# A change to a kernel

A Trainium2 kernel in Tile for eight cores. Each change is traced through the code before it is run; then its result is given, and at the end why.

## The inputs

From the reference program:

~~~python
kernel_name = 'mk_conv_preact_d2_conv_nhwc128_6dbc7b'
~~~

The reference program's inputs, by name, type and shape, before any split over the cores:

~~~text
x: bfloat16 [1, 256, 256, 128]
L0_conv_mask: bfloat16 [1, 256, 256]
L0_conv_gamma: bfloat16 [128]
L0_conv_beta: bfloat16 [128]
L0_conv_Wq: bfloat16 [128, 256]
L0_conv_Wk: bfloat16 [128, 256]
L0_conv_Wv: bfloat16 [128, 256]
L0_conv_Wb: bfloat16 [128, 4]
L0_conv_Wu: bfloat16 [128, 256]
L0_conv_bu: bfloat16 [256]
L0_conv_Wo: bfloat16 [256, 128]
L0_conv_bo: bfloat16 [128]
L1_conv_w_in: bfloat16 [512, 128]
L1_conv_conv_w: bfloat16 [256, 1, 3, 3]
L1_conv_conv_b: bfloat16 [256]
L1_conv_x_proj_w: bfloat16 [4, 40, 256]
L1_conv_dt_w: bfloat16 [4, 256, 8]
L1_conv_dt_b: bfloat16 [4, 256]
L1_conv_A_logs: bfloat16 [1024, 16]
L1_conv_Ds: bfloat16 [1024]
L1_conv_ln_w: bfloat16 [256]
L1_conv_ln_b: bfloat16 [256]
L1_conv_w_out: bfloat16 [128, 256]
~~~

## The kernel

This version passes the check below. Parts that the changes do not touch are left out, as marked.

~~~python
import numpy as np
import concourse.bass as bass
from concourse import mybir
from concourse.kernels.custom_comms import mesh
bf = mybir.dt.bfloat16
f32 = mybir.dt.float32
i32 = mybir.dt.int32
OP = mybir.AluOpType
AF = mybir.ActivationFunctionType
AX = mybir.AxisListType
GROUPS = [list(range(8))]
PSUM = bass.MemoryType.PSUM
DRAM = bass.MemoryType.DRAM
def input_shard_spec():
    k8 = ("core_a", "core_b", "hbm")
    k4 = ("core_a", "core_b")
    return {
        "x": (None, k8, None, None),
        "L1_conv_x_proj_w": (k4, None, None),
        "L1_conv_dt_w": (k4, "hbm", None),
        "L1_conv_dt_b": (k4, "hbm"),
        "L1_conv_A_logs": (k8, None),
        "L1_conv_Ds": (k8,),
    }
def tile_plan():
# ... lines 26 to 32 left out
    for n, (a, b, turned) in enumerate(quads):
        t0 = (a, 15 - b) if turned else (a, b)
        A, B = t0
# ... lines 36 to 38 left out
    return tiles
def seen_as(j, k):
    if j < 28:
        return (j // 4) * 4 + ((j % 4) ^ k)
    if j < 30:
        return 28 + ((j - 28) ^ (k >> 1))
    return 30 + ((j - 30) ^ ((k & 1) ^ (k >> 1)))
def kernel(tc, ins, outs):
# ... lines 47 to 50 left out
    rev = pid // 4
    tiles = tile_plan()
    where = {t: (r, j) for r in range(8) for j, t in enumerate(tiles[r])}
# ... lines 54 to 67 left out
        for j, (A, B) in enumerate(tiles[r]):
            own_np[r, 3 * j : 3 * j + 3] = [16 * (B % 8), 16 * A, B // 8]
    own_d = nc.inline_tensor(own_np, name="own_table")
    xg = nc.dram_tensor("xg", [128, 256, 2, 128], bf)
    pb_all = nc.dram_tensor("pb_all", [8, 4, 8192], bf)
    ys = nc.dram_tensor("ys", [128, 8, 8192], bf)
    yr = nc.dram_tensor("yr", [128, 8, 8192], bf)
    fg = [nc.dram_tensor(f"fg{g}", [128, 8, 2048], bf) for g in range(4)]
    x_in = ins["x"]
    W = {n[3:] if n.startswith("L0_") else n[8:]: a for n, a in ins.items() if n != "x"}
    V, S, P, T = nc.vector, nc.scalar, nc.gpsimd, nc.tensor
    with tc.tile_pool(name="const", bufs=1) as cp:
        identf = cp.tile([128, 128], f32, name="identf")
        nc.sync.dma_start(identf[:], eye_d[:, :])
        ident = cp.tile([128, 128], bf, name="ident")
        V.tensor_copy(ident[:], identf[:])
        grp = cp.tile([128, 128], f32, name="grp")
        nc.sync.dma_start(grp[:], grp_d[:, :])
        mhalf = cp.tile([128, 64], f32, name="mhalf")
        V.memset(mhalf[:], -0.5)
        ones = cp.tile([128, 128], bf, name="ones")
        V.memset(ones[:], 1.0)
        onesf = cp.tile([128, 128], f32, name="onesf")
        V.memset(onesf[:], 1.0)
        ones256 = cp.tile([128, 128], bf, name="ones256")
        V.memset(ones256[:], 1.0 / 256.0)
        r2 = cp.tile([128, 1], f32, name="r2")
        b2 = cp.tile([128, 1], f32, name="b2")
        def group_norm_affine(pool, psum, blocks, rt, bt, eps, tag):
            gram = psum.tile([128, 512], f32, name="gram", tag="gram")
# ... lines 98 to 100 left out
            gsum = psum.tile([128, 512], f32, name="gsum", tag="gsum")
            for i, blk in enumerate(blocks):
                T.matmul(gsum[:, 0:1], blk, ones[:, 0:1], start=(i == 0), stop=(i == n - 1))
            st = pool.tile([128, 2], f32, name="st" + tag)
            dg = pool.tile([128, 128], f32, name="dg" + tag)
# ... lines 106 to 108 left out
            sg = pool.tile([128, 8, 2], f32, name="sg" + tag)
            mesh.tile_mesh_allgather_device(tc, sg[:], st[:], "R p f -> S p R f", replica_groups=GROUPS)
            tot = pool.tile([128, 2], f32, name="tot" + tag)
            V.reduce_sum(tot[:], sg[:].rearrange("p r f -> p f r"), axis=AX.X)
            mps = psum.tile([128, 512], f32, name="mps", tag="gsum")
            T.matmul(mps[:, 0:2], grp[:], tot[:], start=True, stop=True)
            mv = pool.tile([128, 2], f32, name="mv" + tag)
            V.tensor_copy(mv[:], mps[:, 0:2])
            sq = pool.tile([128, 1], f32, name="sq" + tag)
            V.tensor_tensor(sq[:], mv[:, 0:1], mv[:, 0:1], OP.mult)
            va = pool.tile([128, 1], f32, name="va" + tag)
            V.tensor_tensor(va[:], mv[:, 1:2], sq[:], OP.subtract)
            vb = pool.tile([128, 1], f32, name="vb" + tag)
# ... lines 122 to 124 left out
        with tc.tile_pool(name="l0", bufs=1) as lp, tc.tile_pool(name="l0w", bufs=2) as wp:
            xt = lp.tile([128, 64, 128], bf, name="xt")
# ... lines 127 to 131 left out
            wq = lp.tile([128, 256], bf, name="wq")
            wk = lp.tile([128, 256], bf, name="wk")
            wv = lp.tile([128, 256], bf, name="wv")
            wu = lp.tile([128, 256], bf, name="wu")
            wb = lp.tile([128, 4], bf, name="wb")
            wo = lp.tile([128, 2, 128], bf, name="wo")
# ... lines 138 to 140 left out
            bo = lp.tile([1, 128], bf, name="bo")
            nc.scalar.dma_start(bo[:], W["conv_bo"].rearrange("(o c) -> o c", o=1))
            small = lp.tile([128, 4], bf, name="small")
# ... lines 144 to 146 left out
            smallf = lp.tile([128, 4], f32, name="smallf")
            V.tensor_copy(smallf[:], small[:])
            hbu = lp.tile([128, 2], f32, name="hbu")
            V.tensor_scalar(hbu[:], smallf[:, 2:4], 0.5, None, OP.mult)
            mfull = lp.tile([128, 2, 256], bf, name="mfull")
            nc.scalar.dma_start(mfull[:], W["conv_mask"][0].rearrange("(b p) v -> p b v", p=128))
            mown = lp.tile([32, 256], bf, name="mown")
# ... lines 154 to 156 left out
            r1 = lp.tile([128, 1], f32, name="r1")
            b1 = lp.tile([128, 1], f32, name="b1")
            xnT = lp.tile([128, 8192], bf, name="xnT")
            bias = lp.tile([128, 2, 4, 256], bf, name="bias")
            mT = lp.tile([128, 32, 2], f32, name="mT")
            x2 = lp.tile([128, 64, 128], bf, name="x2")
            with tc.tile_pool(name="l0pa", bufs=1, space=PSUM) as pa:
                group_norm_affine(lp, pa, [xt[:, i, :] for i in range(64)], r1, b1, 1e-5, "a")
                rb = lp.tile([128, 128], bf, name="rb")
                bb = lp.tile([128, 128], bf, name="bb")
                for src, dst in ((r1, rb), (b1, bb)):
                    rw = wp.tile([128, 128], f32, name="rw")
                    V.tensor_scalar(rw[:], onesf[:], src[:], None, OP.mult)
                    rp = pa.tile([128, 512], f32, name="rp", tag="gsum")
                    T.matmul(rp[:, 0:128], rw[:], identf[:], start=True, stop=True)
                    V.tensor_copy(dst[:], rp[:, 0:128])
                for b in range(2):
                    mp = pa.tile([128, 512], f32, name="mp", tag="gram")
                    T.matmul(mp[:, 0:32], mown[:, 128 * b : 128 * b + 128], ident[0:32, 0:32], start=True, stop=True)
                    V.tensor_copy(mT[:, :, b], mp[:, 0:32])
                st6 = lp.tile([128, 64, 6], f32, name="st6")
                mv = lp.tile([128, 64, 2], f32, name="mv")
                for q in range(8):
                    sl = slice(8 * q, 8 * q + 8)
                    x1 = wp.tile([128, 8, 128], bf, name="x1")
                    V.tensor_tensor(x1[:], xt[:, sl, :], rb[:].unsqueeze(1).to_broadcast([128, 8, 128]), OP.mult)
                    x1b = wp.tile([128, 8, 128], bf, name="x1b")
# ... lines 184 to 187 left out
                    ve = wp.tile([128, 8], f32, name="ve")
                    V.tensor_scalar(ve[:], mv[:, sl, 1], 1e-5, None, OP.add)
                    rs = wp.tile([128, 8], f32, name="rs")
                    P.tensor_tensor(rs[:], ve[:], mhalf[:, 0:8], OP.pow)
                    nm = wp.tile([128, 8], f32, name="nm")
                    V.scalar_tensor_tensor(nm[:], mv[:, sl, 0], -1.0, rs[:], OP.mult, OP.mult)
                    xn = wp.tile([128, 8, 128], bf, name="xn")
                    for i in range(8):
                        V.tensor_scalar(xn[:, i, :], x1b[:, i, :], rs[:, i : i + 1], nm[:, i : i + 1], OP.mult, OP.add)
                    for hh in range(2):
                        tp = pa.tile([128, 512], bf, name="tp", tag="tp", bufs=2)
# ... lines 199 to 204 left out
                pbT = lp.tile([4, 8192], bf, name="pbT")
                for q in range(16):
                    pp = pa.tile([4, 512], f32, name="pp", tag="pp", bufs=2)
# ... lines 208 to 212 left out
                pbs = lp.tile([128, 2, 4, 256], bf, name="pbs")
# ... lines 214 to 218 left out
                mb = lp.tile([128, 2, 256], f32, name="mb")
# ... lines 220 to 226 left out
            with (
                tc.tile_pool(name="l0pb", bufs=1, space=PSUM) as pb,
                tc.tile_pool(name="l0r", bufs=3) as rp_,
            ):
                for row in range(32):
                    xr = xnT[:, 256 * row : 256 * row + 256]
                    qT = rp_.tile([128, 2, 256], bf, name="qT")
                    kT = rp_.tile([128, 2, 256], bf, name="kT")
                    vt = rp_.tile([128, 2, 256], bf, name="vt")
                    th = rp_.tile([128, 2, 256], bf, name="th")
                    for kind, w, dst in (("q", wq, qT), ("k", wk, kT), ("u", wu, th), ("v", wv, vt)):
                        pr = pb.tile([128, 2, 256], f32, name="pr", tag="pr", bufs=1)
# ... lines 239 to 252 left out
                    for qb in range(2):
                        sc = pb.tile([128, 4, 256], f32, name="sc", tag="sc", bufs=2)
# ... lines 255 to 265 left out
                        ngm = rp_.tile([128, 4], f32, name="ngm")
                        V.tensor_reduce(ngm[:], sc[:], axis=AX.X, op=OP.max, negate=True)
                        E = rp_.tile([128, 4, 256], bf, name="E")
                        sm = rp_.tile([128, 4], f32, name="sm")
# ... lines 270 to 273 left out
                        ri = rp_.tile([128, 4], f32, name="ri")
                        V.reciprocal(ri[:], sm[:])
                        En = rp_.tile([128, 4, 256], bf, name="En")
                        for h in range(4):
                            V.tensor_scalar(En[:, h, :], E[:, h, :], ri[:, h : h + 1], 0.5, OP.mult, OP.mult)
                        et = pb.tile([128, 8, 128], bf, name="et", tag="et", bufs=1)
# ... lines 280 to 282 left out
                        ets = rp_.tile([128, 8, 128], bf, name="ets")
# ... lines 284 to 287 left out
                        ov = pb.tile([128, 2, 128], f32, name="ov", tag="ov", bufs=1)
# ... lines 289 to 295 left out
                        og = rp_.tile([128, 2, 128], bf, name="og")
# ... lines 297 to 299 left out
                        fo = pb.tile([128, 128], f32, name="fo", tag="fo", bufs=1)
# ... lines 301 to 311 left out
            with tc.tile_pool(name="l0pc", bufs=1, space=PSUM) as pc:
                group_norm_affine(lp, pc, [x2[:, i, :] for i in range(64)], r2, b2, 1e-5, "b")
        with tc.tile_pool(name="l1c", bufs=1) as kp:
            sel = kp.tile([128, 4, 128], bf, name="sel")
            wc = kp.tile([128, 9, 256], bf, name="wc")
            wx = kp.tile([128, 2, 96], bf, name="wx")
            dtw = kp.tile([8, 128], bf, name="dtw")
            sv = kp.tile([128, 8], f32, name="sv")
            negA = kp.tile([128, 16], f32, name="negA")
            dsd = kp.tile([128, 128], bf, name="dsd")
            carry = kp.tile([128, 16], f32, name="carry")
            wz = kp.tile([128, 256], bf, name="wz")
            wout = kp.tile([128, 2, 128], bf, name="wout")
            lnw = kp.tile([128, 4], f32, name="lnw")
            V.memset(carry[:], 0.0)
            with (
                tc.tile_pool(name="pre", bufs=1) as qp,
                tc.tile_pool(name="prep", bufs=1, space=PSUM) as pq,
            ):
                self32 = qp.tile([128, 512], f32, name="self32")
                nc.sync.dma_start(self32[:], sel_d[bass.ds(kdir, 1), :, :].rearrange("o p f -> (o p) f"))
                V.tensor_copy(sel[:].rearrange("p a b -> p (a b)"), self32[:])
                wi = qp.tile([128, 2, 128], bf, name="wi")
                cwt = qp.tile([128, 2, 9], bf, name="cwt")
                cbt = qp.tile([128, 2], bf, name="cbt")
                xpw = qp.tile([40, 2, 128], bf, name="xpw")
# ... lines 338 to 346 left out
                cwv = qp.tile([128, 4, 18], f32, name="cwv")
# ... lines 348 to 356 left out
                cws = qp.tile([128, 18], f32, name="cws")
                nc.sync.dma_start(cws[:], cwv[:, bass.ds(kdir, 1), :].rearrange("p o t -> p (o t)"))
                V.tensor_copy(sv[:, 0:2], cbt[:])
                for hf in range(2):
                    for t in range(9):
                        ws = qp.tile([128, 128], bf, name="ws", bufs=2)
                        V.tensor_scalar(ws[:], wi[:, hf, :], cws[:, 9 * hf + t : 9 * hf + t + 1], None, OP.mult)
                        wps = pq.tile([128, 128], bf, name="wps", bufs=2)
# ... lines 365 to 367 left out
                for hf in range(2):
                    xps = pq.tile([128, 128], bf, name="wps", bufs=2)
                    T.transpose(xps[:, 0:40], xpw[:, hf, :], ident[0:40, 0:40])
                    V.tensor_copy(wx[:, hf, 0:8], xps[:, 0:8])
                    V.tensor_copy(wx[:, hf, 32:48], xps[:, 8:24])
                    V.tensor_copy(wx[:, hf, 64:80], xps[:, 24:40])
                dtl = qp.tile([128, 8], bf, name="dtl")
                nc.sync.dma_start(dtl[:], W["dt_w"][0])
                dps = pq.tile([128, 128], bf, name="wps", bufs=2)
                T.transpose(dps[0:8, :], dtl[:], ident[:])
                V.tensor_copy(dtw[:], dps[0:8, :])
                sb_ = qp.tile([128, 8], bf, name="sb_")
# ... lines 380 to 386 left out
                al = qp.tile([128, 16], bf, name="al")
                nc.sync.dma_start(al[:], W["A_logs"][:, :])
                ea = qp.tile([128, 16], f32, name="ea")
                S.activation(ea[:], al[:], AF.Exp)
                V.tensor_scalar(negA[:], ea[:], -1.0, None, OP.mult)
                wzl = qp.tile([128, 2, 128], bf, name="wzl")
                nc.sync.dma_start(wzl[:], W["w_in"][256:512, :].rearrange("(h d) c -> d h c", d=128))
                wol = qp.tile([128, 256], bf, name="wol")
                nc.sync.dma_start(wol[:], W["w_out"][:, :])
                for hf in range(2):
                    zps = pq.tile([128, 128], bf, name="wps", bufs=2)
                    T.transpose(zps[:], wzl[:, hf, :], ident[:])
                    V.tensor_copy(wz[:, 128 * hf : 128 * hf + 128], zps[:])
                    ops_ = pq.tile([128, 128], bf, name="wps", bufs=2)
                    T.transpose(ops_[:], wol[:, 128 * hf : 128 * hf + 128], ident[:])
                    V.tensor_copy(wout[:, hf, :], ops_[:])
            scan_phase(tc, nc, dict(
                xg=xg, ys=ys, sel=sel, wc=wc, wx=wx, dtw=dtw, sv=sv, negA=negA, dsd=dsd, carry=carry,
                ident=ident, ones=ones, r2=r2, b2=b2, rev=rev, where=where,
            ))
            mesh.tile_mesh_alltoall_device(tc, yr[:, :, :], ys[:, :, :], replica_groups=GROUPS)
            final_phase(tc, nc, dict(
                xg=xg, yr=yr, fg=fg, ident=ident, ones256=ones256, wz=wz, wout=wout, lnw=lnw, r2=r2, b2=b2,
                own_d=own_d, pid=pid, tiles=tiles, out=outs[0],
            ))
def scan_phase(tc, nc, e):
    V, S, P, T = nc.vector, nc.scalar, nc.gpsimd, nc.tensor
    xg, ys, sel, wc, wx, dtw, sv = e["xg"], e["ys"], e["sel"], e["wc"], e["wx"], e["dtw"], e["sv"]
    negA, dsd, carry, ident, ones = e["negA"], e["dsd"], e["carry"], e["ident"], e["ones"]
    r2, b2, rev, where = e["r2"], e["b2"], e["rev"], e["where"]
    NCH = 32
    with (
        tc.tile_pool(name="ld", bufs=2) as ld,
        tc.tile_pool(name="pad", bufs=3) as pdp,
        tc.tile_pool(name="chk", bufs=2) as ck,
        tc.tile_pool(name="tmp", bufs=1) as tm,
        tc.tile_pool(name="bc", bufs=3) as bcp,
        tc.tile_pool(name="nn", bufs=3) as nn,
        tc.tile_pool(name="rows", bufs=2, space=DRAM) as dr,
        tc.tile_pool(name="py", bufs=1, space=PSUM) as py,
        tc.tile_pool(name="pw", bufs=1, space=PSUM) as pw,
        tc.tile_pool(name="pp", bufs=2, space=PSUM) as pp,
    ):
        pads = {}
        def load_lines(g):
            xr = ld.tile([128, 8, 2, 128], bf, name="xr")
            xc = ld.tile([128, 8, 2, 128], bf, name="xc")
            nc.sync.dma_start(xr[:], xg[:, bass.ds(rev * (248 - 16 * g) + 8 * g, 8), :, :])
            f0, r0 = 8 * g, 248 - 8 * g
            p0 = rev * (r0 % 128 - f0 % 128) + f0 % 128
            bk = rev * (r0 // 128 - f0 // 128) + f0 // 128
            nc.sync.dma_start(
                xc[:], xg[bass.ds(p0, 8), :, bass.ds(bk, 1), :].rearrange("w (hb h) o c -> h w hb (o c)", hb=2)
            )
            pad = pdp.tile([128, 10, 258], bf, name="pad")
            pads[g] = pad
            P.memset(pad[:, :, 0:1], 0.0)
            P.memset(pad[:, :, 257:258], 0.0)
            for j0 in range(0, 8, 2):
                tp = pp.tile([128, 2, 2, 128], f32, name="tp", tag="pp")
                for jj in range(2):
                    for b in range(2):
                        j = j0 + jj
                        o = tp[:, jj, b, :]
                        T.matmul(o, xr[:, j, b, :], sel[:, 0, :], start=True, stop=False)
                        T.matmul(o, xr[:, 7 - j, 1 - b, :], sel[:, 1, :], start=False, stop=False)
                        T.matmul(o, xc[:, j, b, :], sel[:, 2, :], start=False, stop=False)
                        T.matmul(o, xc[:, 7 - j, 1 - b, :], sel[:, 3, :], start=False, stop=True)
                S.activation(
                    pad[:, 1 + j0 : 3 + j0, 1:257], tp[:].rearrange("p a b t -> p a (b t)"),
                    AF.Identity, bias=b2[:], scale=r2[:],
                )
            if g == 0:
                P.memset(pad[:, 0, :], 0.0)
            else:
                V.tensor_copy(pad[:, 0, :], pads[g - 1][:, 8, :])
                V.tensor_copy(pads[g - 1][:, 9, :], pad[:, 1, :])
            if g == NCH - 1:
                P.memset(pad[:, 9, :], 0.0)
        def prepare(i):
            pad = pads[i]
            xcv = ck.tile([128, 2, 2, 1024], bf, name="xcv")
            for s in range(4):
                for hf in range(2):
                    cps = pp.tile([128, 512], f32, name="cps", tag="pp")
                    for t in range(9):
                        lo, po = divmod(t, 3)
                        T.matmul(
                            cps[:].rearrange("p (a b) -> p a b", a=2), wc[:, t, 128 * hf : 128 * hf + 128],
                            pad[:, 2 * s + lo : 2 * s + lo + 2, po : po + 256], start=(t == 0), stop=(t == 8),
                        )
                    S.activation(
                        xcv[:, hf, :, 256 * s : 256 * s + 256], cps[:].rearrange("p (j e) -> p e j", e=2),
                        AF.Silu, bias=sv[:, hf : hf + 1],
                    )
            rw = ck.tile([96, 2048], bf, name="rw", bufs=1)
            for s in range(4):
                xps = pp.tile([96, 512], f32, name="xps", tag="pp")
                ee, c0 = divmod(512 * s, 1024)
                for hf in range(2):
                    T.matmul(xps[0:80, :], wx[:, hf, 0:80], xcv[:, hf, ee, c0 : c0 + 512], start=(hf == 0), stop=(hf == 1))
                S.copy(rw[0:80, 512 * s : 512 * s + 512], xps[0:80, :])
            bd = dr.tile([16, 2048], bf, name="bd")
            cd = dr.tile([16, 2048], bf, name="cd")
            nc.sync.dma_start(bd[:], rw[32:48, :])
            nc.sync.dma_start(cd[:], rw[64:80, :])
            c2 = tm.tile([48, 1024], bf, name="c2")
            nc.sync.dma_start(c2[32:48, :], rw[64:80, 0:1024])
            gg = tm.tile([48, 1024], bf, name="gg")
            V.tensor_tensor(gg[32:48, :], rw[32:48, 0:1024], c2[32:48, :], OP.mult)
            v = tm.tile([128, 2048], f32, name="v")
            for s in range(4):
                dps = pp.tile([128, 512], f32, name="dps", tag="pp")
                T.matmul(dps[:], dtw[:], rw[0:8, 512 * s : 512 * s + 512], start=True, stop=True)
                S.activation(v[:, 512 * s : 512 * s + 512], dps[:], AF.Identity, bias=sv[:, 2:3])
            ab = tm.tile([128, 2048], f32, name="ab")
            S.activation(ab[:], v[:], AF.Abs)
            S.activation(ab[:], ab[:], AF.Exp, scale=-1.0)
            S.activation(ab[:], ab[:], AF.Ln, bias=1.0)
            dl = ck.tile([128, 2, 1024], f32, name="dl")
            V.scalar_tensor_tensor(dl[:].rearrange("p a b -> p (a b)"), v[:], 0.0, ab[:], OP.max, OP.add)
            dl2 = ck.tile([128, 1024], f32, name="dl2")
            P.tensor_tensor(dl2[:], dl[:, 0, :], dl[:, 1, :], OP.add)
            dx = ck.tile([128, 2, 1024], bf, name="dx")
            V.tensor_tensor(dx[:], dl[:], xcv[:, 0], OP.mult)
            gdx = ck.tile([128, 1024], bf, name="gdx", bufs=1)
            for s in range(2):
                gps = pp.tile([128, 512], f32, name="gps", tag="pp")
                T.matmul(gps[:], ones[32:48, :], gg[32:48, 512 * s : 512 * s + 512], start=True, stop=True)
                V.tensor_tensor(gdx[:, 512 * s : 512 * s + 512], gps[:], dx[:, 0, 512 * s : 512 * s + 512], OP.mult)
            return dict(xcv=xcv, bd=bd, cd=cd, dl=dl, dl2=dl2, dx=dx, gdx=gdx)
        def scan_n(i, c, yp, n):
            bt = bcp.tile([128, 2, 1024], bf, name="bt")
            ct = bcp.tile([128, 2, 1024], bf, name="ct")
            nc.sync.dma_start(bt[:].rearrange("p a b -> p (a b)"), c["bd"][n, :].partition_broadcast(128))
            nc.sync.dma_start(ct[:].rearrange("p a b -> p (a b)"), c["cd"][n, :].partition_broadcast(128))
            u = nn.tile([128, 2, 1024], bf, name="u")
            V.tensor_tensor(u[:], c["dx"][:], bt[:], OP.mult)
            ea = nn.tile([128, 2, 1024], bf, name="ea")
            S.activation(ea[:], c["dl"][:], AF.Exp, scale=negA[:, n : n + 1])
            a2 = nn.tile([128, 1024], f32, name="a2")
            S.activation(a2[:], c["dl2"][:], AF.Exp, scale=negA[:, n : n + 1])
            vv = nn.tile([128, 1024], bf, name="vv")
            P.tensor_tensor(vv[:], ea[:, 1, :], u[:, 0, :], OP.mult)
            w = pw.tile([128, 1024], f32, name="w")
            for s in range(2):
                sl = slice(512 * s, 512 * s + 512)
                T.matmul(w[:, sl], ident[:], u[:, 1, sl], start=True, stop=False)
                T.matmul(w[:, sl], ident[:], vv[:, sl], start=False, stop=True)
            G = nn.tile([128, 2, 1028], bf, name="G")
            Gf = G[:].rearrange("p a b -> p (a b)")
            S.copy(Gf[:, 1027:1028], carry[:, n : n + 1])
            V.tensor_tensor_scan(Gf[:, 1028:2052], a2[:], w[:], carry[:, n : n + 1], OP.mult, OP.add)
            S.copy(carry[:, n : n + 1], Gf[:, 2051:2052])
            P.tensor_tensor(Gf[:, 0:1024], ea[:, 0, :], Gf[:, 1027:2051], OP.mult)
            cg = nn.tile([128, 2, 1024], bf, name="cg", bufs=2)
            V.tensor_tensor(cg[:], G[:, :, 0:1024], ct[:], OP.mult)
            for h in range(2):
                for s in range(2):
                    sl = slice(512 * s, 512 * s + 512)
                    T.matmul(yp[:, h, sl], ident[:], cg[:, h, sl], start=False, stop=(n == 15))
        def scan_chunk(i, c, between):
            yp = py.tile([128, 2, 1024], f32, name="yp")
            for h in range(2):
                for s in range(2):
                    sl = slice(512 * s, 512 * s + 512)
                    T.matmul(yp[:, h, sl], dsd[:], c["xcv"][:, 0, h, sl], start=True, stop=False)
            for s in range(2):
                sl = slice(512 * s, 512 * s + 512)
                T.matmul(yp[:, 0, sl], ident[:], c["gdx"][:, sl], start=False, stop=False)
            for n in range(16):
                scan_n(i, c, yp, n)
                between(n)
            yt = ck.tile([128, 16, 8, 16], bf, name="yt", bufs=1)
            yv = yt[:].rearrange("p B l (q e) -> p e l B q", e=2)
            for h in range(2):
                src = yp[:, h, :].rearrange("p (l B q) -> p l B q", l=8, B=16)
                for l in range(8):
                    S.copy(yv[:, h, l], src[:, l])
            for B in range(16):
                r, j = where[(i // 2, B)]
                o = j * 256 + (i % 2) * 128
                nc.sync.dma_start(ys[:, r, o : o + 128], yt[:, B].rearrange("p l q -> p (l q)"))
        load_lines(0)
        load_lines(1)
        nxt = prepare(0)
        for i in range(NCH):
            cur = nxt
            hold = {}
            def between(n):
                if n == 2 and i + 2 < NCH:
                    load_lines(i + 2)
                if n == 6 and i + 1 < NCH:
                    hold["c"] = prepare(i + 1)
            scan_chunk(i, cur, between)
            nxt = hold.get("c")
def final_phase(tc, nc, e):
    V, S, P, T = nc.vector, nc.scalar, nc.gpsimd, nc.tensor
    xg, yr, fg, ident, ones256 = e["xg"], e["yr"], e["fg"], e["ident"], e["ones256"]
    wz, wout, lnw, r2, b2 = e["wz"], e["wout"], e["lnw"], e["r2"], e["b2"]
    tiles, out, pid = e["tiles"], e["out"], e["pid"]
    with (
        tc.tile_pool(name="fin", bufs=1) as fp,
        tc.tile_pool(name="fyl", bufs=2) as fy,
        tc.tile_pool(name="fw", bufs=2) as fw,
        tc.tile_pool(name="fps", bufs=2, space=PSUM) as ps,
    ):
        xo = fp.tile([128, 4, 16, 128], bf, name="xo")
        tab = fp.tile([1, 96], i32, name="tab")
        nc.sync.dma_start(tab[:], e["own_d"][bass.ds(pid, 1), :])
        epsc = fp.tile([128, 1], f32, name="epsc")
# ... lines 598 to 607 left out
        zT = fp.tile([128, 2, 4, 16, 8, 16], bf, name="zT")
        for g in range(4):
            for w0 in range(0, 16, 4):
                tp = ps.tile([128, 512], bf, name="tp", tag="tp", bufs=1)
                for w in range(4):
                    T.transpose(tp[:, 128 * w : 128 * w + 128], xo[:, g, w0 + w, :], ident[:])
                xoT = fw.tile([128, 512], bf, name="xoT")
                S.activation(xoT[:], tp[:], AF.Identity, bias=b2[:], scale=r2[:])
                for hf in range(2):
                    zp = ps.tile([128, 512], f32, name="zp", tag="zp", bufs=1)
# ... lines 618 to 621 left out
        fin = fp.tile([128, 4, 16, 128], bf, name="fin")
        for g in range(4):
            yl = fy.tile([128, 8, 8, 256], bf, name="yl")
# ... lines 625 to 627 left out
            yz = fw.tile([128, 2, 16, 8, 16], bf, name="yz")
            for jp in range(4):
                yp = ps.tile([128, 2, 2, 256], f32, name="yp", tag="yp", bufs=1)
# ... lines 631 to 645 left out
                ysb = fw.tile([128, 2, 512], bf, name="ysb")
                S.copy(ysb[:], yp[:].rearrange("p f j t -> p f (j t)"))
                mp = ps.tile([128, 512], f32, name="mp", tag="mp", bufs=1)
                for hf in range(2):
                    T.matmul(mp[:], ones256[:], ysb[:, hf, :], start=(hf == 0), stop=(hf == 1))
                yc = fw.tile([128, 2, 512], bf, name="yc")
                for hf in range(2):
                    V.tensor_tensor(yc[:, hf, :], ysb[:, hf, :], mp[:], OP.subtract)
                sq = fw.tile([128, 2, 512], bf, name="sq")
                V.tensor_tensor(sq[:], yc[:], yc[:], OP.mult)
                vp = ps.tile([128, 512], f32, name="vp", tag="vp", bufs=1)
                for hf in range(2):
                    T.matmul(vp[:], ones256[:], sq[:, hf, :], start=(hf == 0), stop=(hf == 1))
                rs = fw.tile([128, 512], f32, name="rs")
                S.activation(rs[:], vp[:], AF.Ln, bias=epsc[:])
                S.activation(rs[:], rs[:], AF.Exp, scale=-0.5)
                yn = fw.tile([128, 2, 512], bf, name="yn")
# ... lines 663 to 673 left out
            for w0 in range(0, 16, 4):
                op = ps.tile([128, 4, 128], f32, name="op", tag="op", bufs=1)
# ... lines 676 to 686 left out
            for r in range(8):
                for jj in range(8):
                    A, B = tiles[r][8 * g + jj]
# ... lines 690 to 695 left out
~~~

## The check

Each version is built for the chip and then run in the instruction-level simulator with its race detector on. The run must end, and the outputs must be finite and agree with the reference within bounds. A version can fail by a data race, a semaphore race, a deadlock, NaN or inf, wrong values, a read of memory that it has not written, or a refusal by the build. The simulator fills memory that was never written with NaN and refuses most reads of bytes that still belong to an earlier tile. Tile gives a tile its slot at its first write; tiles of one tag take their slots in the order in which the code first writes them, while other ready work may be reordered; a deadlock over slots is found when the kernel is built. The race detector takes semaphore waits and drains, with what follows from them, as order. Queue order serves between TensorE's matmuls and transposes, except in the row-tile case below; on another engine it does not order a compute instruction's write after an earlier compute instruction's read, whatever the distance. It also counts as data races, when nothing orders them, two engines on one PSUM bank and 32-partition quadrant, reads included; two matmuls from different row tiles of one tiling mode into one bank and quadrant; and two Pool instructions in which different Q7 cores both read or both write the same 16 partitions, the cores being counted from each operand's start partition. A wait on an engine's compute instruction covers its earlier compute instructions. Most reads of SBUF or PSUM bytes last written under another tensor's name are refused, padding included.

## Change 1, to the kernel above

~~~diff
--- before.py
+++ after.py
@@ -319,11 +319,9 @@
             sv = kp.tile([128, 8], f32, name="sv")
             negA = kp.tile([128, 16], f32, name="negA")
             dsd = kp.tile([128, 128], bf, name="dsd")
-            carry = kp.tile([128, 16], f32, name="carry")
             wz = kp.tile([128, 256], bf, name="wz")
             wout = kp.tile([128, 2, 128], bf, name="wout")
             lnw = kp.tile([128, 4], f32, name="lnw")
-            V.memset(carry[:], 0.0)
             with (
                 tc.tile_pool(name="pre", bufs=1) as qp,
                 tc.tile_pool(name="prep", bufs=1, space=PSUM) as pq,
@@ -369,8 +367,8 @@
                     xps = pq.tile([128, 128], bf, name="wps", bufs=2)
                     T.transpose(xps[:, 0:40], xpw[:, hf, :], ident[0:40, 0:40])
                     V.tensor_copy(wx[:, hf, 0:8], xps[:, 0:8])
-                    V.tensor_copy(wx[:, hf, 32:48], xps[:, 8:24])
-                    V.tensor_copy(wx[:, hf, 64:80], xps[:, 24:40])
+                    V.tensor_copy(wx[:, hf, 48:64], xps[:, 8:24])
+                    V.tensor_copy(wx[:, hf, 32:48], xps[:, 24:40])
                 dtl = qp.tile([128, 8], bf, name="dtl")
                 nc.sync.dma_start(dtl[:], W["dt_w"][0])
                 dps = pq.tile([128, 128], bf, name="wps", bufs=2)
@@ -401,8 +399,8 @@
                     T.transpose(ops_[:], wol[:, 128 * hf : 128 * hf + 128], ident[:])
                     V.tensor_copy(wout[:, hf, :], ops_[:])
             scan_phase(tc, nc, dict(
-                xg=xg, ys=ys, sel=sel, wc=wc, wx=wx, dtw=dtw, sv=sv, negA=negA, dsd=dsd, carry=carry,
-                ident=ident, ones=ones, r2=r2, b2=b2, rev=rev, where=where,
+                xg=xg, ys=ys, sel=sel, wc=wc, wx=wx, dtw=dtw, sv=sv, negA=negA, dsd=dsd,
+                ident=ident, r2=r2, b2=b2, rev=rev, where=where,
             ))
             mesh.tile_mesh_alltoall_device(tc, yr[:, :, :], ys[:, :, :], replica_groups=GROUPS)
             final_phase(tc, nc, dict(
@@ -412,22 +410,41 @@
 def scan_phase(tc, nc, e):
     V, S, P, T = nc.vector, nc.scalar, nc.gpsimd, nc.tensor
     xg, ys, sel, wc, wx, dtw, sv = e["xg"], e["ys"], e["sel"], e["wc"], e["wx"], e["dtw"], e["sv"]
-    negA, dsd, carry, ident, ones = e["negA"], e["dsd"], e["carry"], e["ident"], e["ones"]
+    negA, dsd, ident = e["negA"], e["dsd"], e["ident"]
     r2, b2, rev, where = e["r2"], e["b2"], e["rev"], e["where"]
     NCH = 32
+    NU = NCH * 32
+    ET = mybir.EngineType
     with (
-        tc.tile_pool(name="ld", bufs=2) as ld,
-        tc.tile_pool(name="pad", bufs=3) as pdp,
+        tc.tile_pool(name="fix", bufs=1) as fx,
+        tc.tile_pool(name="ld", bufs=1) as ld,
+        tc.tile_pool(name="xcvp", bufs=3) as xp,
         tc.tile_pool(name="chk", bufs=2) as ck,
         tc.tile_pool(name="tmp", bufs=1) as tm,
-        tc.tile_pool(name="bc", bufs=3) as bcp,
-        tc.tile_pool(name="nn", bufs=3) as nn,
+        tc.tile_pool(name="eap", bufs=6) as ep,
+        tc.tile_pool(name="cgp", bufs=4) as gp,
         tc.tile_pool(name="rows", bufs=2, space=DRAM) as dr,
+        tc.tile_pool(name="pu", bufs=2, space=PSUM) as pu,
         tc.tile_pool(name="py", bufs=1, space=PSUM) as py,
-        tc.tile_pool(name="pw", bufs=1, space=PSUM) as pw,
-        tc.tile_pool(name="pp", bufs=2, space=PSUM) as pp,
+        tc.tile_pool(name="pc", bufs=1, space=PSUM) as pc,
+        tc.tile_pool(name="pp", bufs=1, space=PSUM) as pp,
     ):
-        pads = {}
+        pads = [fx.tile([128, 10, 258], bf, name=f"pad{i}") for i in range(2)]
+        for p_ in pads:
+            P.memset(p_[:], 0.0)
+        hs = [[fx.tile([128, 1028], bf, name=f"h{i}_{j}") for j in range(4)] for i in range(2)]
+        for t in hs[1]:
+            P.memset(t[:], 0.0)
+        eyes = fx.tile([128, 2, 32, 16], bf, name="eyes")
+        for g in range(4):
+            sl = slice(32 * g, 32 * g + 32)
+            V.tensor_copy(eyes[sl], ident[sl, sl].unsqueeze(1).unsqueeze(3).to_broadcast([32, 2, 32, 16]))
+        todo = {}
+        lines = {}
+        chunks = [dict() for _ in range(NCH)]
+        units = {}
+        def at(step, fn, first=False):
+            todo.setdefault(step, ([], []))[0 if first else 1].append(fn)
         def load_lines(g):
             xr = ld.tile([128, 8, 2, 128], bf, name="xr")
             xc = ld.tile([128, 8, 2, 128], bf, name="xc")
@@ -438,148 +455,240 @@
             nc.sync.dma_start(
                 xc[:], xg[bass.ds(p0, 8), :, bass.ds(bk, 1), :].rearrange("w (hb h) o c -> h w hb (o c)", hb=2)
             )
-            pad = pdp.tile([128, 10, 258], bf, name="pad")
-            pads[g] = pad
-            P.memset(pad[:, :, 0:1], 0.0)
-            P.memset(pad[:, :, 257:258], 0.0)
-            for j0 in range(0, 8, 2):
+            lines[g] = (xr, xc)
+        def light(step, pe, act):
+            hold = {}
+            def first():
+                hold["t"] = pe()
+            at(step, first)
+            at(step + 1, lambda: act(hold["t"]), first=True)
+        def orient(g, q):
+            def pe():
+                xr, xc = lines[g]
                 tp = pp.tile([128, 2, 2, 128], f32, name="tp", tag="pp")
                 for jj in range(2):
                     for b in range(2):
-                        j = j0 + jj
+                        j = 2 * q + jj
                         o = tp[:, jj, b, :]
                         T.matmul(o, xr[:, j, b, :], sel[:, 0, :], start=True, stop=False)
                         T.matmul(o, xr[:, 7 - j, 1 - b, :], sel[:, 1, :], start=False, stop=False)
                         T.matmul(o, xc[:, j, b, :], sel[:, 2, :], start=False, stop=False)
                         T.matmul(o, xc[:, 7 - j, 1 - b, :], sel[:, 3, :], start=False, stop=True)
+                return tp
+            def act(tp):
+                pad, prev = pads[g % 2], pads[(g + 1) % 2]
                 S.activation(
-                    pad[:, 1 + j0 : 3 + j0, 1:257], tp[:].rearrange("p a b t -> p a (b t)"),
+                    pad[:, 1 + 2 * q : 3 + 2 * q, 1:257], tp[:].rearrange("p a b t -> p a (b t)"),
                     AF.Identity, bias=b2[:], scale=r2[:],
                 )
-            if g == 0:
-                P.memset(pad[:, 0, :], 0.0)
-            else:
-                V.tensor_copy(pad[:, 0, :], pads[g - 1][:, 8, :])
-                V.tensor_copy(pads[g - 1][:, 9, :], pad[:, 1, :])
-            if g == NCH - 1:
-                P.memset(pad[:, 9, :], 0.0)
-        def prepare(i):
-            pad = pads[i]
-            xcv = ck.tile([128, 2, 2, 1024], bf, name="xcv")
-            for s in range(4):
-                for hf in range(2):
-                    cps = pp.tile([128, 512], f32, name="cps", tag="pp")
-                    for t in range(9):
-                        lo, po = divmod(t, 3)
+                if q == 0 and g > 0:
+                    V.tensor_copy(pad[:, 0, :], prev[:, 8, :])
+                    V.tensor_copy(prev[:, 9, :], pad[:, 1, :])
+                if q == 3 and g == NCH - 1:
+                    V.memset(pad[:, 9, :], 0.0)
+            return pe, act
+        def conv(c, grp, part):
+            s, hf = divmod(grp, 2)
+            ch = chunks[c]
+            if grp == 0 and part == 0:
+                ch["xcv"] = xp.tile([128, 2, 2048], bf, name="xcv")
+            if part == 0:
+                ch["cps"] = pc.tile([128, 512], f32, name="cps")
+            cps, pad = ch["cps"], pads[c % 2]
+            for t in ((0, 1, 2), (3, 4), (5, 6), (7, 8))[part]:
+                lo, po = divmod(t, 3)
+                T.matmul(
+                    cps[:].rearrange("p (a b) -> p a b", a=2), wc[:, t, 128 * hf : 128 * hf + 128],
+                    pad[:, 2 * s + lo : 2 * s + lo + 2, po : po + 256], start=(t == 0), stop=(t == 8),
+                )
+        def conv_out(c, grp):
+            s, hf = divmod(grp, 2)
+            ch = chunks[c]
+            S.activation(
+                ch["xcv"][:, hf, 512 * s : 512 * s + 512], ch["cps"][:], AF.Identity, bias=sv[:, hf : hf + 1]
+            )
+        def silu(c):
+            f = chunks[c]["xcv"][:].rearrange("p a b -> p (a b)")
+            for q in range(4):
+                S.activation(f[:, 1024 * q : 1024 * q + 1024], f[:, 1024 * q : 1024 * q + 1024], AF.Silu)
+        def proj(c, s):
+            ch = chunks[c]
+            def pe():
+                if s == 0:
+                    ch["rw"] = tm.tile([48, 2048], bf, name="rw")
+                xps = pp.tile([128, 512], f32, name="xps", tag="pp")
+                for hf in range(2):
+                    T.matmul(
+                        xps[0:48, :], wx[:, hf, 0:48], ch["xcv"][:, hf, 512 * s : 512 * s + 512],
+                        start=(hf == 0), stop=(hf == 1),
+                    )
+                return xps
+            def act(xps):
+                S.copy(ch["rw"][:, 512 * s : 512 * s + 512], xps[0:48, :])
+                if s == 3:
+                    ch["cd"] = dr.tile([16, 2048], bf, name="cd")
+                    nc.sync.dma_start(ch["cd"][:], ch["rw"][32:48, :])
+            return pe, act
+        def tokens_b(c):
+            ch = chunks[c]
+            def pe():
+                bp = pp.tile([128, 512], f32, name="bp", tag="pp")
+                for b in range(16):
+                    for hf in range(2):
                         T.matmul(
-                            cps[:].rearrange("p (a b) -> p a b", a=2), wc[:, t, 128 * hf : 128 * hf + 128],
-                            pad[:, 2 * s + lo : 2 * s + lo + 2, po : po + 256], start=(t == 0), stop=(t == 8),
+                            bp[:, 16 * b : 16 * b + 16],
+                            ch["xcv"][:, hf, :].rearrange("p (g b j) -> p b g j", g=4, b=16)[:, b],
+                            wx[:, hf, 48:64], start=(hf == 0), stop=(hf == 1),
                         )
-                    S.activation(
-                        xcv[:, hf, :, 256 * s : 256 * s + 256], cps[:].rearrange("p (j e) -> p e j", e=2),
-                        AF.Silu, bias=sv[:, hf : hf + 1],
-                    )
-            rw = ck.tile([96, 2048], bf, name="rw", bufs=1)
-            for s in range(4):
-                xps = pp.tile([96, 512], f32, name="xps", tag="pp")
-                ee, c0 = divmod(512 * s, 1024)
-                for hf in range(2):
-                    T.matmul(xps[0:80, :], wx[:, hf, 0:80], xcv[:, hf, ee, c0 : c0 + 512], start=(hf == 0), stop=(hf == 1))
-                S.copy(rw[0:80, 512 * s : 512 * s + 512], xps[0:80, :])
-            bd = dr.tile([16, 2048], bf, name="bd")
-            cd = dr.tile([16, 2048], bf, name="cd")
-            nc.sync.dma_start(bd[:], rw[32:48, :])
-            nc.sync.dma_start(cd[:], rw[64:80, :])
-            c2 = tm.tile([48, 1024], bf, name="c2")
-            nc.sync.dma_start(c2[32:48, :], rw[64:80, 0:1024])
-            gg = tm.tile([48, 1024], bf, name="gg")
-            V.tensor_tensor(gg[32:48, :], rw[32:48, 0:1024], c2[32:48, :], OP.mult)
-            v = tm.tile([128, 2048], f32, name="v")
-            for s in range(4):
+                return bp
+            def act(bp):
+                ch["bts"] = ck.tile([128, 16, 16], bf, name="bts")
+                S.copy(ch["bts"][:].rearrange("p a b -> p (a b)"), bp[:, 0:256])
+            return pe, act
+        def delta(c, s):
+            ch = chunks[c]
+            def pe():
                 dps = pp.tile([128, 512], f32, name="dps", tag="pp")
-                T.matmul(dps[:], dtw[:], rw[0:8, 512 * s : 512 * s + 512], start=True, stop=True)
-                S.activation(v[:, 512 * s : 512 * s + 512], dps[:], AF.Identity, bias=sv[:, 2:3])
-            ab = tm.tile([128, 2048], f32, name="ab")
-            S.activation(ab[:], v[:], AF.Abs)
-            S.activation(ab[:], ab[:], AF.Exp, scale=-1.0)
-            S.activation(ab[:], ab[:], AF.Ln, bias=1.0)
-            dl = ck.tile([128, 2, 1024], f32, name="dl")
-            V.scalar_tensor_tensor(dl[:].rearrange("p a b -> p (a b)"), v[:], 0.0, ab[:], OP.max, OP.add)
-            dl2 = ck.tile([128, 1024], f32, name="dl2")
-            P.tensor_tensor(dl2[:], dl[:, 0, :], dl[:, 1, :], OP.add)
-            dx = ck.tile([128, 2, 1024], bf, name="dx")
-            V.tensor_tensor(dx[:], dl[:], xcv[:, 0], OP.mult)
-            gdx = ck.tile([128, 1024], bf, name="gdx", bufs=1)
+                T.matmul(dps[:], dtw[:], ch["rw"][0:8, 512 * s : 512 * s + 512], start=True, stop=True)
+                return dps
+            def act(dps):
+                if s == 0:
+                    ch["dl"] = ck.tile([128, 2048], f32, name="dl")
+                S.activation(ch["dl"][:, 512 * s : 512 * s + 512], dps[:], AF.Identity, bias=sv[:, 2:3])
+            return pe, act
+        def softplus(c):
+            dl = chunks[c]["dl"]
+            for q in range(2):
+                S.activation(dl[:, 1024 * q : 1024 * q + 1024], dl[:, 1024 * q : 1024 * q + 1024], AF.Softplus)
+        def delta_x(c, s):
+            ch = chunks[c]
+            if s == 0:
+                ch["dx"] = tm.tile([128, 2048], bf, name="dx")
+            sl = slice(512 * s, 512 * s + 512)
+            P.tensor_tensor(ch["dx"][:, sl], ch["dl"][:, sl], ch["xcv"][:, 0, sl], OP.mult)
+        def turn(c, s):
+            ch = chunks[c]
+            def pe():
+                tq = pp.tile([128, 4, 128], bf, name="tq", tag="pp")
+                for b in range(4):
+                    T.transpose(
+                        tq[:, b, :],
+                        ch["dx"][:].rearrange("p (g b j) -> p b g j", g=4, b=16)[:, 4 * s + b], ident[:],
+                    )
+                return tq
+            def act(tq):
+                if s == 0:
+                    ch["dxT"] = ck.tile([128, 16, 128], bf, name="dxT")
+                S.copy(ch["dxT"][:, 4 * s : 4 * s + 4, :], tq[:])
+            return pe, act
+        def diagonals(c, s):
+            ch = chunks[c]
+            if s == 0:
+                ch["D"] = ck.tile([128, 16, 32, 16], bf, name="D")
+            V.tensor_tensor(
+                ch["D"][:, 2 * s : 2 * s + 2], eyes[:],
+                ch["bts"][:, 2 * s : 2 * s + 2, :].unsqueeze(2).to_broadcast([128, 2, 32, 16]), OP.mult,
+            )
+        for c in range(NCH):
+            s0 = 32 * c
+            at(s0 - 92, lambda c=c: load_lines(c))
+            for q in range(4):
+                light(s0 - 85 + 2 * q, *orient(c, q))
+                light(s0 - 31 + q, *proj(c, q))
+                light(s0 - 25 + q, *delta(c, q))
+                at(s0 - 18 + 2 * q, lambda c=c, q=q: delta_x(c, q))
+                light(s0 - 10 + 2 * q, *turn(c, q))
+            light(s0 - 27, *tokens_b(c))
+            for grp in range(8):
+                for part in range(4):
+                    at(s0 - 69 + 4 * grp + part, lambda c=c, grp=grp, part=part: conv(c, grp, part))
+                at(s0 - 69 + 4 * grp + 4, lambda c=c, grp=grp: conv_out(c, grp), first=True)
+            at(s0 - 35, lambda c=c: silu(c))
+            at(s0 - 20, lambda c=c: softplus(c))
+            for s in range(8):
+                at(s0 - 24 + 3 * s, lambda c=c, s=s: diagonals(c, s))
+        def fetch(k):
+            c, hf, n = k // 32, k // 16 % 2, k % 16
+            ch = chunks[c]
+            ct = ep.tile([128, 1024], bf, name="ct")
+            nc.sync.dma_start(ct[:], ch["cd"][n, 1024 * hf : 1024 * hf + 1024].partition_broadcast(128))
+            ea = ep.tile([128, 1024], bf, name="ea")
+            S.activation(ea[:], ch["dl"][:, 1024 * hf : 1024 * hf + 1024], AF.Exp, scale=negA[:, n : n + 1])
+            units[k] = dict(ct=ct, ea=ea)
+        def inputs(k):
+            c, hf, n = k // 32, k // 16 % 2, k % 16
+            ch = chunks[c]
+            u = pu.tile([128, 2, 512], f32, name="u")
+            for b in range(16):
+                for gg in range(2):
+                    g = 2 * hf + gg
+                    sl = slice(32 * g, 32 * g + 32)
+                    T.matmul(
+                        u[:, gg, 32 * b : 32 * b + 32], ch["dxT"][sl, b, :], ch["D"][sl, b, :, n],
+                        start=True, stop=True,
+                    )
+            units[k]["u"] = u
+        def scan(k):
+            n = k % 16
+            un = units[k]
+            par, slot, off = k // 16 % 2, n % 4, 4 - n // 4
+            h = hs[par][slot]
+            V.tensor_tensor_scan(
+                h[:, off : off + 1024], un["ea"][:], un["u"][:].rearrange("p a b -> p (a b)"),
+                hs[1 - par][slot][:, off + 1023 : off + 1024], OP.mult, OP.add,
+            )
+            cg = gp.tile([128, 1024], bf, name="cg")
+            P.tensor_tensor(cg[:], h[:, off : off + 1024], un["ct"][:], OP.mult)
+            un["cg"] = cg
+        acc = {}
+        def output(k):
+            c, hf, n = k // 32, k // 16 % 2, k % 16
+            if n == 0:
+                yp = py.tile([128, 1024], f32, name="yp")
+                acc["y"] = yp
+                for s in range(2):
+                    T.matmul(
+                        yp[:, 512 * s : 512 * s + 512], dsd[:],
+                        chunks[c]["xcv"][:, 0, 1024 * hf + 512 * s : 1024 * hf + 512 * s + 512],
+                        start=True, stop=False,
+                    )
+            yp, cg = acc["y"], units.pop(k)["cg"]
             for s in range(2):
-                gps = pp.tile([128, 512], f32, name="gps", tag="pp")
-                T.matmul(gps[:], ones[32:48, :], gg[32:48, 512 * s : 512 * s + 512], start=True, stop=True)
-                V.tensor_tensor(gdx[:, 512 * s : 512 * s + 512], gps[:], dx[:, 0, 512 * s : 512 * s + 512], OP.mult)
-            return dict(xcv=xcv, bd=bd, cd=cd, dl=dl, dl2=dl2, dx=dx, gdx=gdx)
-        def scan_n(i, c, yp, n):
-            bt = bcp.tile([128, 2, 1024], bf, name="bt")
-            ct = bcp.tile([128, 2, 1024], bf, name="ct")
-            nc.sync.dma_start(bt[:].rearrange("p a b -> p (a b)"), c["bd"][n, :].partition_broadcast(128))
-            nc.sync.dma_start(ct[:].rearrange("p a b -> p (a b)"), c["cd"][n, :].partition_broadcast(128))
-            u = nn.tile([128, 2, 1024], bf, name="u")
-            V.tensor_tensor(u[:], c["dx"][:], bt[:], OP.mult)
-            ea = nn.tile([128, 2, 1024], bf, name="ea")
-            S.activation(ea[:], c["dl"][:], AF.Exp, scale=negA[:, n : n + 1])
-            a2 = nn.tile([128, 1024], f32, name="a2")
-            S.activation(a2[:], c["dl2"][:], AF.Exp, scale=negA[:, n : n + 1])
-            vv = nn.tile([128, 1024], bf, name="vv")
-            P.tensor_tensor(vv[:], ea[:, 1, :], u[:, 0, :], OP.mult)
-            w = pw.tile([128, 1024], f32, name="w")
-            for s in range(2):
-                sl = slice(512 * s, 512 * s + 512)
-                T.matmul(w[:, sl], ident[:], u[:, 1, sl], start=True, stop=False)
-                T.matmul(w[:, sl], ident[:], vv[:, sl], start=False, stop=True)
-            G = nn.tile([128, 2, 1028], bf, name="G")
-            Gf = G[:].rearrange("p a b -> p (a b)")
-            S.copy(Gf[:, 1027:1028], carry[:, n : n + 1])
-            V.tensor_tensor_scan(Gf[:, 1028:2052], a2[:], w[:], carry[:, n : n + 1], OP.mult, OP.add)
-            S.copy(carry[:, n : n + 1], Gf[:, 2051:2052])
-            P.tensor_tensor(Gf[:, 0:1024], ea[:, 0, :], Gf[:, 1027:2051], OP.mult)
-            cg = nn.tile([128, 2, 1024], bf, name="cg", bufs=2)
-            V.tensor_tensor(cg[:], G[:, :, 0:1024], ct[:], OP.mult)
-            for h in range(2):
-                for s in range(2):
-                    sl = slice(512 * s, 512 * s + 512)
-                    T.matmul(yp[:, h, sl], ident[:], cg[:, h, sl], start=False, stop=(n == 15))
-        def scan_chunk(i, c, between):
-            yp = py.tile([128, 2, 1024], f32, name="yp")
-            for h in range(2):
-                for s in range(2):
-                    sl = slice(512 * s, 512 * s + 512)
-                    T.matmul(yp[:, h, sl], dsd[:], c["xcv"][:, 0, h, sl], start=True, stop=False)
-            for s in range(2):
-                sl = slice(512 * s, 512 * s + 512)
-                T.matmul(yp[:, 0, sl], ident[:], c["gdx"][:, sl], start=False, stop=False)
-            for n in range(16):
-                scan_n(i, c, yp, n)
-                between(n)
-            yt = ck.tile([128, 16, 8, 16], bf, name="yt", bufs=1)
-            yv = yt[:].rearrange("p B l (q e) -> p e l B q", e=2)
-            for h in range(2):
-                src = yp[:, h, :].rearrange("p (l B q) -> p l B q", l=8, B=16)
-                for l in range(8):
-                    S.copy(yv[:, h, l], src[:, l])
-            for B in range(16):
-                r, j = where[(i // 2, B)]
-                o = j * 256 + (i % 2) * 128
-                nc.sync.dma_start(ys[:, r, o : o + 128], yt[:, B].rearrange("p l q -> p (l q)"))
-        load_lines(0)
-        load_lines(1)
-        nxt = prepare(0)
-        for i in range(NCH):
-            cur = nxt
-            hold = {}
-            def between(n):
-                if n == 2 and i + 2 < NCH:
-                    load_lines(i + 2)
-                if n == 6 and i + 1 < NCH:
-                    hold["c"] = prepare(i + 1)
-            scan_chunk(i, cur, between)
-            nxt = hold.get("c")
+                T.matmul(
+                    yp[:, 512 * s : 512 * s + 512], ident[:], cg[:, 512 * s : 512 * s + 512],
+                    start=False, stop=(n == 15),
+                )
+            if n == 15:
+                if c % 2 == 0 and hf == 0:
+                    acc["yt"] = tm.tile([128, 16, 16, 16], bf, name="yt")
+                yt = acc["yt"]
+                l0 = 8 * (c % 2) + 4 * hf
+                S.copy(
+                    yt[:, :, l0 : l0 + 4, :].rearrange("p B l q -> p l B q"),
+                    yp[:].rearrange("p (l B q) -> p l B q", l=4, B=16),
+                )
+                if c % 2 == 1 and hf == 1:
+                    for B in range(16):
+                        r, j = where[(c // 2, B)]
+                        nc.sync.dma_start(
+                            ys[:, r, 256 * j : 256 * j + 256], yt[:, B].rearrange("p l q -> p (l q)")
+                        )
+        with tc.manual_schedule(engines={ET.DVE, ET.Pool, ET.Activation, ET.PE, ET.SP}):
+            for k in range(-92, NU + 4):
+                early, late = todo.pop(k, ((), ()))
+                for fn in early:
+                    fn()
+                if 0 <= k + 4 < NU:
+                    fetch(k + 4)
+                if 0 <= k + 1 < NU:
+                    inputs(k + 1)
+                if 0 <= k < NU:
+                    scan(k)
+                if 0 <= k - 3 < NU:
+                    output(k - 3)
+                for fn in late:
+                    fn()
+            assert not todo
 def final_phase(tc, nc, e):
     V, S, P, T = nc.vector, nc.scalar, nc.gpsimd, nc.tensor
     xg, yr, fg, ident, ones256 = e["xg"], e["yr"], e["fg"], e["ident"], e["ones256"]
~~~

### Trace

1. Hunks in order.
 - `carry` and its memset go. `wx` gets B in columns 48:64 and C in 32:48 (was 32:48 and 64:80). `carry` and `ones` leave the dict.
 - `scan_phase` pools change. PSUM: `pu` 2 bufs, `py`, `pc` and `pp` 1 each. New fixed tiles `pads` (2), `hs` (2x4), `eyes`.
 - `load_lines` only loads. `orient`, `conv`, `conv_out`, `silu`, `proj`, `tokens_b`, `delta`, `softplus`, `delta_x`, `turn`, `diagonals` are placed on steps by `at`/`light`.
 - `fetch`, `inputs`, `scan`, `output` run per unit k (chunk, half, n) inside `tc.manual_schedule`.

2. `wx`: `proj` uses `wx[:, hf, 0:48]`, giving rw rows 0:8 dt and 32:48 C; `cd` takes `rw[32:48]`. `tokens_b` uses 48:64, B. Columns 8:32 have no printed writer, but the old matmul over 0:80 read them too, and their initialisation belongs to the left-out lines 365-367. No later line reads rw rows 8:32. The new columns 48:64 are written by `V.tensor_copy(wx[:, hf, 48:64], xps[:, 8:24])`.

3. Space. PSUM: `u` is 4096 B, two banks, times 2 = 4; `yp` 2; `cps` 1; `pp` 1; total 8 of 8. SBUF per partition: pads 10320, hs 16448, eyes 2048, ld 8192, xcv 24576, ck (bts 1024, dl 16384, dxT 8192, D 32768) 58368, tm 16384, ct and ea 24576, cg 8192: 169104 B. The constants add about 11 KB, far below 208 KiB.

4. Could `inputs` put different row tiles into one bank? `dxT[sl, b, :]` has K=32 at partition 32g, g=2*hf+gg, and the output is `u[:, gg, 32*b...]`. For hf=0, row tile 0 goes to bank gg=0 and row tile 1 to bank gg=1; for hf=1, tiles 2 and 3. Each bank sees one row tile per unit. At k=16 the slot of k=14 changes from tile 0 to tile 2, but the slot is freed only after scan(14) on VectorE, which itself waited for the matmuls of 14. Start partitions 0/32/64/96 are legal.

5. Sixteen `start=True` writes share a bank in `u`. The Trainium skill states that a first matmul clears bits, not data; each group is a single matmul, so nothing is lost. In `tokens_b`, each pair hf=0,1 ends before the next start in that bank. `cps` and `yp` accumulate over many steps, yet no other group starts in their banks during that time. Each half of `yp` is its own bank.

6. Arithmetic of `u`. Token = 512g+32b+j. `turn` transposes `[g, j]` for block 4s+b, so dxT partition 32g+j holds that token. bts uses the same rearrangement. eyes[32g+j, :, j', :] is 1 at j=j', so D[p,b,j',n] = B there. The product is dx*B at column 32b+j' of half gg. Correct.

7. Does the carried state survive the shared `hs` slots? off = 4 - n//4. For slot 0: n=0 writes 4..1027, n=4 writes 3..1026, n=8 writes 2..1025, n=12 writes 1..1024. The last columns 1027, 1026, 1025, 1024 remain, which are exactly off+1023 for each n. Units 0-15 read `hs[1]`, zeroed by `P.memset(t[:], 0.0)`; units 16-31 read `hs[0]`. Writing n=0 of a half destroys columns of two halves earlier, already read. The Pool read in `cg` covers only the span just written. Rewriting the slot four units later needs the Pool read finished; Tile draws that dependence. The old `carry` was also taken from a bf16 cell.

8. `pads`. Relative to s0=32c, orient acts fall at -84, -82, -80, -78 and conv runs -69..-38. Orient of c+1 fills `prev[:, 9, :]` at -52; conv groups 6 and 7, the only readers of row 9, start at -45. Orient of c+2 rewrites this pad from -20, after conv. Row 8 for the next chunk's row 0 was written at -78. Chunk 0 keeps its zero row 0; for chunk 31 `V.memset(pad[:, 9, :], 0.0)` closes the bottom. The side columns stay 0 because acts write 1:257 and row copies carry zeros.

9. Is the single `pp` slot ever needed by two open tiles? Steps modulo 32: orient 11,13,15,17; proj 1-4; tokens_b 5; delta 7-10; turn 22,24,26,28. No step repeats, and each act is issued with `first=True` on the following step, ahead of that step's late matmuls. `cps`: group ends at -69+4grp+3, `conv_out` early at +4, next group late at +4; group 7 ends against the next chunk's group 0 at -37 in the same order.

10. Other slots for a fixed order. `u(k+1)` is written at step k and needs scan(k-1), one step earlier. `ct`/`ea` live k-4..k, five of six. `cg` lives k..k+3, four of four, with output(k-4) at step k-1. xcv: first write -65, last read step s0+19 by the dsd matmul; the chunk three later writes at s0+31. dl ends s0+27 against s0+40; D ends s0+30 against s0+40; dxT s0+30 against s0+55; dx ends -4 against s0+14; rw -22 against s0+2. xr/xc end -79 against -60. No wait points forward.

11. Producers before readers: silu -35, proj -31..-28 with acts to -27, tokens_b act -26, diagonals -24..-3, delta acts to -21, softplus -20, delta_x -18..-12, turn -10 with acts to -3, fetch(s0) at -4, inputs(s0) at -1. All in order. The range -92..NU+3 consumes every entry, so `assert not todo` holds.

12. `output`: yp is (l4, B16, q16); l0 is 0,4,8,12 over two chunks; the DMA writes 256 tokens at 256j. This equals the old two 128-wide pieces, since xcv is no longer split into even and odd tokens. The old `gdx` term belonged to that split.

13. Operand legality. Pool touches only SBUF (`dx`, `cg`). The scan has one PSUM tensor and a bf16 `[128,1]` initial value; the Trainium skill says VectorE reads such a scalar at its own dtype. diagonals needs at most three free dimensions. Transposes write bf16 contiguous runs.

14. Numbers. The bf16 `ea` now drives the whole recurrence, where an f32 `a2` did over pairs. Each factor carries up to 2^-8 relative error, which compounds when decays lie near 1. Input ranges and the bound are not printed, so no failure follows. `AF.Softplus` replaces Abs/Exp/Ln; it is the same function, though the Trainium skill does not name it in its lists.

15. Weighing: no race, slot cycle or unwritten read follows from the lines. The riskiest new access is the shared `hs` state, closed by `off = 4 - n // 4`. Residual doubt lies in the bf16 decay and in Softplus support. The forecast is a pass.

Verdict before the run: it passes the check (chance of passing: 69 in 100).

### Result

The version was refused by the build.

~~~text
AssertionError: matmul: the stationary operand (lhsT) lowers to [[4096, 128], [512, 4], [1, 32]], which must be a [K, M] pattern with exactly one free dimension (got 3 dims including the partition dim); slice or rearrange lhsT so its free dims merge (the compiler back end: "RHS AP can only have one free dimension")
~~~

## Trying a fix

The build requires a matmul's stationary operand to have exactly one free dimension. The refused pattern has partition step 4096, which is the row of `xcv`, `[128, 2, 2048]`. So it is the operand of `tokens_b`: `rearrange("p (g b j) -> p b g j", g=4, b=16)[:, b]` keeps g with step 512, count 4, and j with step 1, count 32. The two cannot merge, because 512 is not 32. `turn` makes the same slip: the source of a transpose is stationary too, and its view of `dx` has the same gap. A repair must put the 128 tokens of a block side by side and keep partition 32g+j, which gives each bank of `u` one row tile. Storing `xcv` and `dx` as (b g j) does so without a staging tile. Their writers and moving reads can take the strided view instead.

~~~diff
--- before.py
+++ after.py
@@ -506,5 +506,6 @@
             ch = chunks[c]
             S.activation(
-                ch["xcv"][:, hf, 512 * s : 512 * s + 512], ch["cps"][:], AF.Identity, bias=sv[:, hf : hf + 1]
+                ch["xcv"][:, hf, :].rearrange("p (b g j) -> p g b j", b=16, g=4)[:, s],
+                ch["cps"][:].rearrange("p (b j) -> p b j", b=16), AF.Identity, bias=sv[:, hf : hf + 1]
             )
         def silu(c):
@@ -520,5 +521,6 @@
                 for hf in range(2):
                     T.matmul(
-                        xps[0:48, :], wx[:, hf, 0:48], ch["xcv"][:, hf, 512 * s : 512 * s + 512],
+                        xps[0:48, :].rearrange("p (b j) -> p b j", b=16), wx[:, hf, 0:48],
+                        ch["xcv"][:, hf, :].rearrange("p (b g j) -> p g b j", b=16, g=4)[:, s],
                         start=(hf == 0), stop=(hf == 1),
                     )
@@ -538,5 +540,5 @@
                         T.matmul(
                             bp[:, 16 * b : 16 * b + 16],
-                            ch["xcv"][:, hf, :].rearrange("p (g b j) -> p b g j", g=4, b=16)[:, b],
+                            ch["xcv"][:, hf, 128 * b : 128 * b + 128],
                             wx[:, hf, 48:64], start=(hf == 0), stop=(hf == 1),
                         )
@@ -566,5 +568,9 @@
                 ch["dx"] = tm.tile([128, 2048], bf, name="dx")
             sl = slice(512 * s, 512 * s + 512)
-            P.tensor_tensor(ch["dx"][:, sl], ch["dl"][:, sl], ch["xcv"][:, 0, sl], OP.mult)
+            P.tensor_tensor(
+                ch["dx"][:].rearrange("p (b g j) -> p g b j", b=16, g=4)[:, s],
+                ch["dl"][:, sl].rearrange("p (b j) -> p b j", b=16),
+                ch["xcv"][:, 0, :].rearrange("p (b g j) -> p g b j", b=16, g=4)[:, s], OP.mult,
+            )
         def turn(c, s):
             ch = chunks[c]
@@ -574,5 +580,5 @@
                     T.transpose(
                         tq[:, b, :],
-                        ch["dx"][:].rearrange("p (g b j) -> p b g j", g=4, b=16)[:, 4 * s + b], ident[:],
+                        ch["dx"][:, 128 * (4 * s + b) : 128 * (4 * s + b) + 128], ident[:],
                     )
                 return tq
@@ -649,6 +655,6 @@
                 for s in range(2):
                     T.matmul(
-                        yp[:, 512 * s : 512 * s + 512], dsd[:],
-                        chunks[c]["xcv"][:, 0, 1024 * hf + 512 * s : 1024 * hf + 512 * s + 512],
+                        yp[:, 512 * s : 512 * s + 512].rearrange("p (b j) -> p b j", b=16), dsd[:],
+                        chunks[c]["xcv"][:, 0, :].rearrange("p (b g j) -> p g b j", b=16, g=4)[:, 2 * hf + s],
                         start=True, stop=False,
                     )
~~~

Both stationary operands become 128 adjacent elements, one free dimension. Position 128b+32g+j holds token 512g+32b+j, so `bts`, `dxT` and `D` keep their meaning, and the projection and `dsd` matmuls still read tokens in order. `silu` is elementwise over the whole tile, so order does not matter there. Tile sizes and step numbers stay. The added risk is a missed consumer or a shape check on a rearranged view. Larger is what the refusal hid: `AF.Softplus`, the bf16 decay, and races in the new schedule. Chance of passing: 66 in 100.

The patched version passed the check.

The pass confirms that the (b g j) order of `xcv` and `dx` satisfies the build and keeps the outputs within bounds; the patched version was not run on a chip. The patch cures the fault for the check and gives up no part of the change. The `turn` hunk was never run alone, so it is not shown that the old view of `dx` would have been refused. No other printed stationary operand has two free dimensions. The text before the patch says that a repair must put the 128 tokens side by side; that is too strict, since the message asks only for one free dimension per stationary operand, and separate matmuls over the 32 adjacent tokens of each g, written to output partitions 32g, would also meet it.

## Why change 1 failed

The deciding rule comes from the build's message: a matmul's stationary operand is a `[K, M]` pattern whose free dimensions merge into one. Before the change, the printed stationary operands were plain slices or whole tiles, such as `xr[:, j, b, :]`, `wx[:, hf, 0:80]` and `wzl[:, hf, :]`. The token data in `xcv` entered matmuls only as the moving operand.

On a chip. The build refuses this version, so no program exists and nothing reaches a chip.

The trace in hindsight. Step 13 went wrong. It headed itself "Operand legality" and closed with "Transposes write bf16 contiguous runs", which concerns the output. It never lowered the inputs of the new matmuls and transposes to step/count pairs, and it did not mention `tokens_b` at all.

Step 6 had the view in hand ("bts uses the same rearrangement") and checked only which token lands where. That arithmetic is right, but it silently assumed that any view that can be indexed may be stationary.

The PSUM total, the SBUF sum of 169104 bytes for the scan pools and the step offsets recount correctly. The doubts in step 14 about bf16 `ea` and `AF.Softplus` are untouched by the repair, and the patched version passed. Step 15 was therefore wrong to call the shared `hs` state the riskiest new access and to leave doubt only over the bf16 decay and Softplus: the access that was refused is the stationary view in `tokens_b`.

To carry over. When a change feeds a rearranged or sliced view to a matmul as `lhsT` or to a PE transpose as its input, write the view out as step/count pairs and check that its free dimensions merge into one. If the storage order or the view is changed to achieve that, check that every writer, reader and output column follows the new token order.
